# A change to a kernel

A Trainium2 kernel in raw Bass. Each change is traced through the code before it is run; then its result is given, and at the end why.

## The inputs

From the reference program:

~~~python
kernel_name = 'mk_adj_preln_d2_adj_r2_8ea906'
~~~

The reference program's inputs, by name, type and shape:

~~~text
x: float32 [2048, 256]
adj: int32 [2048, 2048]
L0_gnn_W_self: float32 [256, 256]
L0_gnn_b_self: float32 [256]
L0_gnn_W_nb: float32 [256, 256]
L0_gnn_b_nb: float32 [256]
L0_gnn_W_comb: float32 [512, 256]
L0_gnn_b_comb: float32 [256]
L1_gnn_in_W: float32 [256, 256]
L1_gnn_in_b: float32 [256]
L1_gnn_out_W: float32 [256, 256]
L1_gnn_out_b: float32 [256]
L1_gnn_r_W: float32 [256, 768]
L1_gnn_r_b: float32 [256]
L1_gnn_z_W: float32 [256, 768]
L1_gnn_z_b: float32 [256]
L1_gnn_h_W: float32 [256, 768]
L1_gnn_h_b: float32 [256]
L1_gnn_o1_W: float32 [256, 256]
L1_gnn_o1_b: float32 [256]
L1_gnn_o2_W: float32 [256, 256]
L1_gnn_o2_b: float32 [256]
~~~

## The kernel

This version passes the check below. Parts that the changes do not touch are left out, as marked.

~~~python
import concourse.bass as bass
from concourse import mybir
from contextlib import ExitStack
FP32 = mybir.dt.float32
FP16 = mybir.dt.float16
BF16 = mybir.dt.bfloat16
INT32 = mybir.dt.int32
ALU = mybir.AluOpType
ACT = mybir.ActivationFunctionType
P = 128
N = 2048
D = 256
NT = N // P
FT = D // P
NB = 4
BN = N // NB
BT = BN // P
GATES = 3 * D
KG = 6
STEPS = 5
HALF = NT // 2
M1, M2, M3, M4, M5, M6, M7 = range(7)
PLAIN = (M1, M6, M5, M2, M7, M3, M4)
EARLY = (M1, M2, M6, M5, M7, M3, M4)
LATE = (M1, M5, M2, M6, M3, M7, M4)
GATE = (M1, M5, M6, M2, M7, M3, M4)
FIRST = -2
LOADS = (M1, M6, M5, M2, M7, M3, M4)
SLOTS = 6
PARTS, AT_U2, AT_U3 = 9, 3, 9
ORDER = (0, 2, 1, 3)
LEAVES = ("L11", "L22", "L12", "L21")
SCALE = 2.0 ** 11
EPS = 1e-5
RING = 3
LEAD = 3
C_ID, C_ONE, C_END = 0, P, 2 * P
STAGE_AT = [8, 13, 14]
H2_BANKS = [6, 6, 6, 4]
H2_AT = 12
HIGH_AT = [1, 4, 8]
LOW_AT = [2, 5, 9]
TURN_AT = [4, 7, 10, 12]
WARM = 10
def graph_net(nc, x, adj, w_in, w_out, wg_t, w0_t, w_comb, w_o, cols, b_comb, o2_b, consts, out):
    ctx = ExitStack()
    with ctx:
        def sb(name, shape, dt):
            return ctx.enter_context(nc.sbuf_tensor(name, shape, dt))
        def sem(name):
            return ctx.enter_context(nc.semaphore(name))
        fused_d = nc.dram_tensor("fused_d", [P, 4, GATES], FP32, kind="Internal").ap()
        x1_d = nc.dram_tensor("x1_d", [P, NT, D], FP32, kind="Internal").ap()
        quad_d = nc.dram_tensor("quad_d", [2, 2, 7, P, HALF, BN], FP16, kind="Internal").ap()
        KB = 1024
# ... lines 56 to 58 left out
        def at(name, offset, shape, dt):
            return nc.alloc_sbuf_tensor_at(name, shape, dt, offset=slab_at + offset)
        A = at("A", 0, [P, NB, NT, BN], FP16)
        AT = at("AT", 64 * KB, [P, NB, NT, BN], FP16)
        SN = at("SN", 128 * KB, [P, NT, 2, D], FP16)
        work = at("work", 144 * KB, [P, 16384], mybir.dt.uint8)
        WG = at("WG", 160 * KB, [P, KG, GATES], FP32)
        ST = at("ST", 178 * KB, [P, FT, N], FP32)
        H = at("H", 194 * KB, [P, FT, BN], FP32)
        DR = at("DR", 198 * KB, [P, N], FP16)
# ... lines 69 to 72 left out
        LF = at("LF", 32 * KB, [P, 7, HALF, 2, P], FP16)
# ... lines 74 to 83 left out
        XS = at("XS", 152 * KB, [P, 4, BN], FP32)
# ... lines 85 to 94 left out
        TT = at("TT", 0, [P, 2, 2, BN], FP32)
        wo = at("wo", 8 * KB, [P, 2, 2 * D], FP32)
        ob = at("ob", 12 * KB, [P, D], FP32)
        cst = sb("cst", [P, C_END], FP32)
        id16 = sb("id16", [P, P], FP16)
        col = sb("col", [P, 16], FP32)
        gcol = sb("gcol", [P, 2, 6], FP32)
# ... lines 102 to 115 left out
        W12 = wflat[:, 3072:4096].rearrange("p (k n) -> p k n", k=4)
        bias0 = wflat[:, 4096:4096 + D]
        u_tmp = wflat[:, 4096 + D:4096 + 2 * D]
        mask = DR[:, :].rearrange("p (r n) -> p r n", r=4)
# ... lines 120 to 122 left out
        Hf = H[:, :, :].rearrange("p k n -> p (k n)")
        one_col = cst[:, C_ONE:C_ONE + P]
        late = [A[:, c, 8:16, :].rearrange("p t n -> p (t n)").bitcast(FP32) for c in range(4)]
        wgR = [late[w][:, 0:2 * GATES].rearrange("p (k n) -> p k n", k=2) for w in range(2)]
        b_combR = late[0][:, 2 * GATES:2 * GATES + D]
        ioR = late[2][:, 0:4 * D].rearrange("p (w j f) -> p w j f", w=2, j=2)
        w0R = late[2][:, 4 * D:8 * D].rearrange("p (j n) -> p j n", j=2)
        wcR = late[3][:, 0:4 * D].rearrange("p (j n) -> p j n", j=4)
        L0 = late[3][:, 4 * D:4 * D + 4 * P].rearrange("p (k r) -> p k r", k=4)
        h32 = AT[:, 1, :, :].rearrange("p t n -> p (t n)").bitcast(FP32).rearrange("p (t d) -> p t d", t=NT)
        scaled = AT[:, 2, :, :].rearrange("p t n -> p (t n)").bitcast(FP32)[:, 0:4 * GATES].rearrange(
            "p (w j n) -> p w j n", w=2, j=2)
        fusedS = AT[:, 3, :, :].rearrange("p t n -> p (t n)").bitcast(FP32)[:, 0:4 * GATES].rearrange(
            "p (k n) -> p k n", k=4)
        bank = [ctx.enter_context(nc.psum_tensor(f"bank{i}", [P, 512], FP32)) for i in range(8)]
        gate_bank = bank[4:8]
        ld_c, ld_w0, ld_o = sem("ld_c"), sem("ld_w0"), sem("ld_o")
        ld_w = [sem(f"ld_w_{w}") for w in ("in", "out")]
        ld_x = [sem(f"ld_x{i}") for i in range(2)]
        ld_ring = [sem(f"ld_ring{i}") for i in range(RING)]
        st_fused, st_x1, st_out = sem("st_fused"), sem("st_x1"), sem("st_out")
        id16_ready = sem("id16_ready")
        left_ready = sem("left_ready")
        fused_ready = sem("fused_ready")
        fused_out = sem("fused_out")
        w12_out = sem("w12_out")
        setup_done = sem("setup_done")
        w12_sum, gsum, gcol_out = sem("w12_sum"), sem("gsum"), sem("gcol_out")
        warm = sem("warm")
        var_ready, sqrt_ready = sem("var_ready"), sem("sqrt_ready")
        h_ready = sem("h_ready")
        h_hi, h_lo = sem("h_hi"), sem("h_lo")
        hT_ready, hT_act, hT_dve = sem("hT_ready"), sem("hT_act"), sem("hT_dve")
        conv = sem("conv")
        tr_ready = sem("tr_ready")
        at_act, at_dve = sem("at_act"), sem("at_dve")
        mask_ready, mask_used = sem("mask_ready"), sem("mask_used")
        agg_act, agg_dve = sem("agg_act"), sem("agg_dve")
        rdeg_ready = sem("rdeg_ready")
# ... lines 162 to 187 left out
        def quad(m, c, half):
            return m[:, c, :, :].rearrange("p (u h q) n -> p u h (q n)", u=2, h=2)[:, :, half, :]
        def half_banks(g):
            return bank[4 * (g % 2):4 * (g % 2) + 4]
        def x_of(n):
            return (X11, X12, X21, X22) if n >= 0 else first_X[n - FIRST]
        def xt_of(n):
            return (XT2, XT3, XT4) if n >= 0 else first_XT[n - FIRST]
        def xs_of(n):
            return XS if n >= 0 else first_XS
        def rt_of(n):
            return (RT2 if n >= 0 else first_RT2), RT3, RT4
        def bufs_of(n):
            return gate_buf if n >= 0 else first_gate
        def gate_place(n, j, op):
            return (LATE if n == FIRST + 1 and j == 0 else GATE).index(op)
        def place(n, x, op):
            return (EARLY if n % 2 == 0 and x == 0 else PLAIN).index(op)
        def act_place(n, x, what):
            return (("m1", "c11", "m5") if n % 2 == 0 and x == 0 else ("m1", "m5", "c11")).index(what)
        def leaf_tiles(p):
            return [(f, BT * (2 * p + h) + q) for f in range(2) for h in range(2) for q in range(BT)]
        @block.sync
        def _(sp):
            x_v = x.rearrange("(t p) d -> p t d", p=P)
            for w, w_half in enumerate((w_in, w_out)):
                sp.dma_start(ioR[:, w], w_half.rearrange("(j p) f -> p j f", p=P)).then_inc(ld_w[w], 16)
                sp.dma_start(wgR[w],
                             wg_t[w * D:w * D + D, :].rearrange("(k p) n -> p k n", p=P)).then_inc(ld_w[w], 16)
            for h in range(2):
                sp.dma_start(xs[:, 8 * h:8 * h + 8, :], x_v[:, 8 * h:8 * h + 8, :]).then_inc(ld_x[h], 16)
            sp.dma_start(w0R, w0_t.rearrange("(j p) n -> p j n", p=P)).then_inc(ld_w0, 16)
            sp.dma_start(wcR, w_comb.rearrange("(j p) n -> p j n", p=P)).then_inc(ld_w0, 16)
            adj_v = adj.rearrange("(b h r p) (c w) -> b c h p r w", b=NB, h=2, r=2, p=P, c=4)
            for k in range(2 * 4 * NB):
                b, c, h = k // 8, k // 2 % 4, k % 2
                if k >= RING:
                    sp.wait_ge(conv, 2 * (k - RING + 1))
# ... lines 226 to 234 left out
            for y, m in ((0, AT), (1, A)):
                for i, (op, c, half) in enumerate(((M5, 1, 0), (M6, 1, 1), (M7, 0, 0), (M4, 0, 1))):
                    sp.wait_ge(quad_sum, 4 * y + i + 1)
                    sp.dma_start(quad_d[y, 0, op].rearrange("p (u q) n -> p u (q n)", u=2),
                                 quad(m, c, half)).then_inc(sums_out[y], 16)
            sp.wait_ge(st_fused, 16)
            sp.wait_ge(sums_out[0], 16 * 4)
            own_v = [wg_t[2 * D + w * P:2 * D + w * P + P, :].rearrange("p (j f c) -> p j f c", j=3, f=2)
                     for w in range(2)]
            fused_v = fused_d.rearrange("p (w k) (j f c) -> p w j k f c", w=2, j=3, f=2)
# ... lines 245 to 248 left out
            for y, m in ((0, AT), (1, A)):
                for i, op in enumerate((M5, M6, M7, M4)):
                    o = spare[i][:, :, :] if i < 2 else quad(m, 2, i - 2)
                    sp.wait_ge(quad_sum, 8 + 4 * y + i + 1)
# ... lines 253 to 273 left out
            out_v = out.rearrange("(t p) d -> p t d", p=P)
            for b in range(NB):
                sp.wait_ge(o2_dve, 2 * (b + 1))
                sp.dma_start(out_v[:, BT * b:BT * b + BT, :], res[:, BT * b:BT * b + BT, :]).then_inc(st_out, 16)
            sp.wait_ge(st_out, 16 * NB)
        @block.gpsimd
        def _(pool):
            pool.wait_ge(ld_c, 48)
            for w in range(2):
                pool.wait_ge(ld_w[w], 32)
                for j in range(2):
                    nc.gpsimd.tensor_scalar(scaled[:, w, j, :], wgR[w][:, j, :], col[:, 2 * w + j:2 * w + j + 1], None,
                                            ALU.mult).then_inc(gsum, 1)
                pool.wait_ge(gsum, 3 * w + 2)
                nc.gpsimd.tensor_tensor(scaled[:, w, 0, :], scaled[:, w, 0, :], scaled[:, w, 1, :],
                                        ALU.add).then_inc(gsum, 1)
            pool.wait_ge(fused_out, 8)
            pool.dma_start(fused_d, fusedS).then_inc(st_fused, 16)
            for b in range(NB):
                pool.wait_ge(x1_ready, BT * (b + 1))
                pool.dma_start(x1_d[:, BT * b:BT * b + BT, :], xs[:, BT * b:BT * b + BT, :]).then_inc(st_x1, 16)
        @block.tensor
        def _(pe):
            ident = cst[:, C_ID:C_ID + P]
            def mm(o, l, r, start, stop, again=False):
                return pe.matmul(o, l, r, start=start, stop=stop, skip_group_check=again)
            pe.wait_ge(warm, 2)
            for e in range(WARM):
                mm(bank[7][:, :], idle16[:, 0:P], idle16[:, :], True, True)
            for e in range(4):
                w, f = e // 2, e % 2
                if f == 0:
                    pe.wait_ge(ld_w[w], 32)
                if e >= 2:
                    pe.wait_ge(fused_out, 2 * (e - 1))
                for part, (lo, hi) in enumerate(((0, 512), (512, GATES))):
                    for j in range(2):
                        last = mm(bank[4 + 2 * (e % 2) + part][:, 0:hi - lo], ioR[:, w, j, f * P:f * P + P],
                                  wgR[w][:, j, lo:hi], j == 0, j == 1)
                    last.then_inc(fused_ready, 1)
            def turn_h(b):
                pe.wait_ge(h_ready, b + 1)
                if b == 0:
                    pe.wait_ge(gcol_out, 1)
                else:
                    pe.wait_ge(hT_act, b)
                    pe.wait_ge(hT_dve, b)
                for f in range(FT):
                    for q in range(BT):
                        last = pe.transpose(bank[6 + f][:, q * P:q * P + P],
                                            h32[:, BT * b + q, f * P:f * P + P], ident)
                last.then_inc(hT_ready, 1)
            pe.wait_ge(ld_c, 48)
            pe.wait_ge(ld_w0, 32)
            for w in range(2):
                for i in range(2):
                    for j in range(2):
                        last = mm(bank[w][:, i * D:i * D + D], w0R[:, j, w * D + i * P:w * D + i * P + P],
                                  wcR[:, 2 * w + j, :], j == 0, j == 1)
            last.then_inc(w12_sum, 1)
            def biases():
                pe.wait_ge(left_ready, 1)
                pe.wait_ge(fused_out, 8)
                for j in range(4):
                    mm(bank[7][:, 0:D], L0[:, j, :], wcR[:, j, :], j == 0, False)
                mm(bank[7][:, 0:D], cst[0:1, C_ONE:C_ONE + P], b_combR[0:1, :], False, True)
                pe.wait_ge(gsum, 6)
                for w in range(2):
                    for t in range(6):
                        last = mm(bank[6][:, 6 * w + t:6 * w + t + 1], scaled[:, w, 0, t * P:t * P + P],
                                  cst[:, C_ONE:C_ONE + 1], True, True)
                last.then_inc(setup_done, 1)
            def turn_adj(i):
                b, m = i // NT, i % NT
                pe.wait_ge(conv, 4 * (4 * b + m // 4 + 1))
                if i == 0:
                    pe.wait_ge(id16_ready, 1)
                    pe.wait_ge(fused_out, 8)
                if i >= 3:
                    if i % 2 == 1:
                        pe.wait_ge(at_act, (i - 3) // 2 + 1)
                    else:
                        pe.wait_ge(at_dve, (i - 3) // 2 + 1)
                o = bank[3 + (i + 1) % 3][:, 0:256].bitcast(FP16)
                for q in range(BT):
                    last = pe.transpose(o[:, q * P:q * P + P], A[:, m // BT, BT * b + q, m % BT * P:m % BT * P + P], id16[:, :])
                last.then_inc(tr_ready, 1)
            def mean_sum(i):
                b, m = i // NT, i % NT
                pe.wait_ge(mask_ready, i + 1)
                if m % BT == 0 and b == 0:
                    pe.wait_ge(h_hi, m // BT + 1)
                    pe.wait_ge(h_lo, m // BT + 1)
                if m == 0 and b == 0:
                    pe.wait_ge(w12_out, 1)
                if m == 0 and b > 0:
                    pe.wait_ge(agg_act, b)
                    pe.wait_ge(agg_dve, b)
                    pe.wait_ge(rdeg_ready, b)
                mk = mask[:, i % 4, :]
                for s in range(2):
                    for f in range(FT):
                        mm(bank[f][:, :], hi_lo[:, m, s, f * P:f * P + P], mk, m == 0 and s == 0,
                           m == NT - 1 and s == 1)
                for q in range(BT):
                    last = pe.matmul(bank[2][:, BT * b + q:BT * b + q + 1], mk[:, q * P:q * P + P],
                                     one16[:, 0:1], start=(i == 0 and q == 0), stop=(m == NT - 1),
                                     skip_group_check=True)
                last.then_inc(mask_used, 1)
            def dense(b, half):
                if b == 0:
# ... lines 385 to 389 left out
                for q in (2 * half, 2 * half + 1):
# ... lines 391 to 393 left out
                    for f in range(FT):
                        mm(bank[6 + q % 2][:, 0:D], ST[:, f, n0:n0 + P], W12[:, f, :], f == 0, f == 1)
                pe.wait_ge(agg_act, b + 1)
                pe.wait_ge(agg_dve, b + 1)
                for q in (2 * half, 2 * half + 1):
                    o = bank[6 + q % 2]
                    for f in range(FT):
                        last = mm(o[:, D:2 * D], H[:, f, q * P:q * P + P], W12[:, 2 + f, :], f == 0, f == 1)
                    last.then_inc(dense_ready, 1)
            def turn_h2(b):
                pe.wait_ge(h2_ready, b + 1)
                pair = H2_BANKS[b]
                for f in range(FT):
                    for q in range(BT):
                        last = pe.transpose(bank[pair + f][:, q * P:q * P + P], h2[:, q, f * P:f * P + P], ident)
                last.then_inc(h2T_ready, 1)
            for i in range(LEAD):
                turn_adj(i)
            biases()
            for i in range(NT * NB):
                mean_sum(i)
                if i in TURN_AT:
                    turn_h(TURN_AT.index(i))
                if i % NT == H2_AT and i > NT:
                    turn_h2(i // NT - 1)
                if i + LEAD < NT * NB:
                    turn_adj(i + LEAD)
                if i % NT == NT - 1:
                    dense(i // NT, 0)
                if i % NT == 1 and i > NT:
                    dense(i // NT - 1, 1)
            def spread(b, m0, m1):
                def node_tile(m, first, end):
                    for s in range(2):
                        for f in range(FT):
                            l = SN[:, m, s, f * P:f * P + P]
                            start, stop = first and s == 0, end and s == 1
                            mm(half_banks(b)[f][:, :], l, AT[:, b, m, :], start, stop)
                            last = mm(half_banks(b)[2 + f][:, :], l, A[:, b, m, :], start, stop)
                    return last
                node_tile(m0, m0 == 0, False)
                if m0 + 1 < min(m1, NT - 1):
                    with pe.Fori(m0 + 1, min(m1, NT - 1)) as m:
                        node_tile(m, False, False)
                if m1 == NT:
                    last = node_tile(NT - 1, False, True)
                    return last
            def spread_degrees(w):
                for t in range(NT):
                    last = mm(gate_bank[t // BT][:, (t % BT) * P:(t % BT) * P + P], one16[:, :],
                              diag[:, w, t, :], True, True)
                    if t % BT == BT - 1:
                        last.then_inc(deg_ready, 1)
            def leaf(p, op, o):
                f, h = {"L11": (0, 0), "L12": (0, 1), "L22": (1, 1), "L21": (1, 0)}[op]
                for q in range(BT):
                    n0 = (2 * p + h) * BN + q * P
                    last = pe.transpose(o[:, q * P:q * P + P], ST[:, f, n0:n0 + P], ident)
                last.then_inc(leaf_ready, 1)
            def product(n, x, op, o, k0, k1):
                k = 14 * n + 7 * x + LOADS.index(op)
                b = slot[k % SLOTS]
                if k0 == 0:
                    pe.wait_ge(ld_slot[k % SLOTS], 16 * (k // SLOTS + 1))
                for t in range(k0, k1):
                    for h in range(2):
                        last = mm(o[:, :], LF[:, op, t, h, :], b[:, t, :],
                                  t == 0 and h == 0 and op in (M1, M5, M6),
                                  t == HALF - 1 and h == 1, True)
                if k1 == HALF:
                    last.then_inc(prod_ready, 1)
            def products(n, x):
                s, p = n // 2, n % 2
# ... lines 467 to 470 left out
                def second_uses(op):
                    if op == M2:
                        pe.wait_ge(prod_act, 3 * done + act_place(n, x, "m1") + 1)
                    if op == M7:
                        pe.wait_ge(prod_dve, 5 * done + 1)
                    if op == M3:
                        pe.wait_ge(prod_act, 3 * done + act_place(n, x, "m5") + 1)
                    if op == M4:
                        pe.wait_ge(prod_dve, 5 * done + 2)
# ... lines 480 to 512 left out
            def gate_group(n, j, last_step):
# ... lines 514 to 526 left out
                else:
                    third = {M1: r_state[:, 0, :], M2: r_state[:, 3, :], M3: r_state[:, 2, :],
                             M4: rt4[:, :], M5: r_state[:, 1, :], M6: rt2[:, :], M7: rt3[:, :]}
                def part(op, o, alone=False):
                    for k in range(FT):
                        mm(o[:, :], W7[:, op, j, k, :], right[op][:, k, :],
                           k == 0 and (alone or op in (M1, M5, M6)), False, True)
                    mm(o[:, :], W7[:, op, j, 2, :], third[op], False, True, True).then_inc(part_ready, 1)
                def turn_fresh():
                    if j == 0 and p == 1 and not last_step:
                        other = half_banks(g - 1)
                        pe.wait_ge(node_ready, 4 * u)
                        for e in range(4):
                            leaf(0, LEAVES[e], other[e])
# ... lines 541 to 645 left out
            def out1(b):
# ... lines 647 to 653 left out
                for o in range(2):
                    for f in range(FT):
                        last = mm(bank[2 * (b % 2) + o][:, :], wo[:, f, o * P:o * P + P],
                                  ST[:, f, b * BN:b * BN + BN], f == 0, f == 1)
                    last.then_inc(o1_ready, 1)
            def out2(b):
                pe.wait_ge(o1_act, 2 * (b + 1))
                if b == 0:
                    pe.wait_ge(value_ready, 24 * STEPS)
                if b >= 2:
                    pe.wait_ge(o2_dve, 2 * (b - 1))
                for q in range(BT):
                    for o in range(2):
                        last = mm(gate_bank[2 * (b % 2) + q // 2][:, (q % 2) * D:(q % 2) * D + D],
                                  TT[:, b % 2, o, q * P:q * P + P], wo[:, o, D:2 * D], o == 0, o == 1)
                    if q % 2 == 1:
                        last.then_inc(o2_ready, 1)
            out1(0)
            for b in range(NB):
# ... lines 673 to 676 left out
        def _(act):
            def copy(o, i, scale=1.0, **kw):
                return nc.scalar.activation(o, i, ACT.Copy, scale=scale, **kw)
            act.dma_start(cst[:, :], consts).then_inc(ld_c, 16)
            act.dma_start(col[:, :], cols).then_inc(ld_c, 16)
            act.dma_start(b_combR[0:1, :], b_comb).then_inc(ld_c, 16)
            def convert(k, r):
                b, c, h = k // 8, k // 2 % 4, k % 2
                if r == 0:
                    act.wait_ge(ld_ring[k % RING], 16 * (k // RING + 1))
                if k == 16:
                    act.wait_ge(setup_done, 1)
                    act.wait_ge(st_fused, 16)
                t = BT * b + 2 * h + r
                copy(A[:, c, t, :], ring[:, k % RING, r, :],
                     accum_out=degA[:, t, c:c + 1]).then_inc(conv, 1)
            def move_adj(i):
                b, m = i // NT, i % NT
                act.wait_ge(tr_ready, i + 1)
                if i == NT:
                    act.wait_ge(hT_ready, NB)
                    act.wait_ge(h_lo, 4)
                if i == 3 * NT:
                    act.wait_ge(st_fused, 16)
                copy(AT[:, b, m, :], bank[3 + (i + 1) % 3][:, 0:256].bitcast(FP16),
                     accum_out=degT[:, m, b:b + 1]).then_inc(at_act, 1)
            act.wait_ge(warm, 2)
            nc.scalar.activation(nrm[:, 2, 0:1], nrm[:, 3, 0:1], ACT.Sqrt)
            for e in range(4):
                for part, (lo, hi) in enumerate(((0, 512), (512, GATES))):
                    act.wait_ge(fused_ready, 2 * e + part + 1)
                    copy(fusedS[:, e, lo:hi], bank[4 + 2 * (e % 2) + part][:, 0:hi - lo],
                         1.0 / SCALE).then_inc(fused_out, 1)
            act.wait_ge(var_ready, 1)
            nc.scalar.activation(nrm[:, 1, :], nrm[:, 0, :], ACT.Sqrt).then_inc(sqrt_ready, 1)
            for k in range(2):
                for r in range(2):
                    convert(k, r)
            def high(q):
                act.wait_ge(h_ready, q + 1)
                nc.scalar.activation(hi_lo[:, BT * q:BT * q + BT, 0, :], h32[:, BT * q:BT * q + BT, :],
                                     ACT.Relu).then_inc(h_hi, 1)
            def move_h(q):
                act.wait_ge(hT_ready, q + 1)
                nc.scalar.activation(ST[:, 0, q * BN:q * BN + BN], bank[6][:, :], ACT.Relu,
                                     scale=1.0 / SCALE).then_inc(hT_act, 1)
            def combined():
                act.wait_ge(setup_done, 1)
                copy(gcol[:, :, :].rearrange("p w t -> p (w t)"), bank[6][:, 0:12])
                copy(bias0, bank[7][:, 0:D]).then_inc(gcol_out, 1)
            high(0)
            act.wait_ge(w12_sum, 1)
            for w in range(2):
                ins = copy(W12[:, 2 * w:2 * w + 2, :].rearrange("p k n -> p (k n)"), bank[w][:, :])
            ins.then_inc(w12_out, 1)
            def block_end(b):
                def sums():
                    act.wait_ge(mask_used, NT * (b + 1))
                    if b > 0:
                        act.wait_ge(h2T_ready, b)
                        act.wait_ge(sn_lo, b)
                    copy(H[:, 0, :], bank[0][:, :], 1.0 / SCALE).then_inc(agg_act, 1)
                def root():
                    act.wait_ge(var_ready, b + 2)
                    nc.scalar.activation(nrm[:, 1, 0:BT], nrm[:, 0, 0:BT], ACT.Sqrt).then_inc(sqrt_ready, 1)
                def state():
                    act.wait_ge(h2_ready, b + 1)
                    act.wait_ge(st_x1, 16 * (b + 1))
                    copy(SN[:, BT * b:BT * b + BT, 0, :], h2, SCALE).then_inc(sn_hi, 1)
                def turned():
                    act.wait_ge(h2T_ready, b + 1)
                    copy(ST[:, 0, b * BN:b * BN + BN], bank[H2_BANKS[b]][:, :]).then_inc(s_act, 1)
                return sums, root, state, turned
            for i in range(NT * NB):
                k = 2 * (i // 4 + 1) + i % 4 // 2
                if i == 0:
                    move_adj(0)
                if k < 8 * NB:
                    convert(k, i % 2)
                if i % NT == 0 and i:
                    block_end(i // NT - 1)[0]()
                if i % 2 == 0 and i:
                    move_adj(i)
                if i in HIGH_AT:
                    high(HIGH_AT.index(i) + 1)
                if i == LEAD:
                    combined()
                if i - LEAD in TURN_AT:
                    move_h(TURN_AT.index(i - LEAD))
                if i >= NT and i % NT in STAGE_AT:
                    block_end(i // NT - 1)[1 + STAGE_AT.index(i % NT)]()
            sums, root, state, turned = block_end(NB - 1)
            for stage in (sums, root, state, turned):
                stage()
            def out_pq(b):
                act.wait_ge(agg_done, b + 1)
                for f in range(FT):
                    copy(first_X[b // 2][b % 2][:, f, :], half_banks(b)[f][:, :]).then_inc(pq_act, 1)
            def leaf_first(i, order, banks):
                p, k0 = i % 2, BT * (i % 2)
                for op in order:
                    at_op = LEAVES.index(op)
                    act.wait_ge(leaf_ready, 4 * i + at_op + 1)
                    act.wait_ge(leaf_lo, 7 * i)
                    o = banks[op][:, :].rearrange("p (q n) -> p q n", q=BT)
                    copy(fresh[op][:, :, :], o).then_inc(leaf_act, 1)
                    copy(LF[:, (M1, M4, M2)[at_op], k0:k0 + BT, 0, :], o, SCALE).then_inc(leaf_hi, 1)
            def leaf_sums(i):
                k0 = BT * (i % 2)
                for count, op, m in ((2, "S2", M6), (1, "S1", M5), (3, "S3", M7), (4, "S4", M3)):
                    act.wait_ge(leaf_sum, 4 * i + count)
                    copy(LF[:, m, k0:k0 + BT, 0, :], fresh[op][:, :, :], SCALE).then_inc(leaf_hi, 1)
            def products(n, x):
                g = 5 * n + x
# ... lines 791 to 795 left out
                def take(what):
                    op, o, i = {"m1": (M1, m1, a), "m5": (M5, m5, c), "c11": (M2, x1f[:, 0, :], a)}[what]
                    act.wait_ge(prod_ready, base + place(n, x, op) + 1)
                    if what == "m5" and x == 1:
                        act.wait_ge(node_ready, 4 * (n - FIRST))
                    copy(o, i[:, :]).then_inc(prod_act, 1)
                if n % 2 == 0 and x == 0:
                    i = 2 * (n // 2) + 1
# ... lines 804 to 814 left out
            def gate_group(n, j, last_step):
# ... lines 816 to 821 left out
                act.wait_ge(part_ready, 7 * done + gate_place(n, j, M1) + 1)
                copy(m1_buf[:, g % 2, :], a[:, :]).then_inc(part_act, 1)
                act.wait_ge(part_ready, 7 * done + gate_place(n, j, M5) + 1)
                if n == FIRST and j == 1:
                    act.wait_ge(sums_out[4], 16 * 4)
                copy(buf[:, 2, :], c[:, :]).then_inc(part_act, 1)
                fresh_here = j == 0 and p == 1 and not last_step
                if fresh_here:
# ... lines 830 to 858 left out
        def _(dve):
            v = nc.vector
            chain = [0]
            def link(ins):
                chain[0] += 1
                ins.then_inc(dve_chain, 1)
                dve.wait_ge(dve_chain, chain[0])
            def row_stats(tiles, base):
                for t in tiles:
                    if base == 0 and len(tiles) == NT and t % 8 == 0:
                        dve.wait_ge(ld_x[t // 8], 16)
                    ins = v.bn_stats(stat[:, t - base, :], xs[:, t, :])
                link(ins)
            def variance(tiles, base):
                for t in tiles:
                    ins = v.bn_aggr(mv[:, t - base, :], stat[:, t - base, :])
                link(ins)
                n = len(tiles)
                v.tensor_scalar(nrm[:, 0, 0:n], mv[:, 0:n, 1], EPS, None, ALU.add).then_inc(var_ready, 1)
# ... lines 878 to 880 left out
            link(v.tensor_copy(id16[:, :], cst[:, C_ID:C_ID + P]))
            v.tensor_copy(one16[:, :], cst[:, C_ONE:C_ONE + P]).then_inc(id16_ready, 1)
            for j in range(4):
                ins = v.tensor_scalar(L0[:, j, :], one_col, col[:, 4 + j:5 + j], None, ALU.mult)
            ins.then_inc(left_ready, 1)
            row_stats(range(NT), 0)
            variance(range(NT), 0)
            def newton(n, count):
                dve.wait_ge(sqrt_ready, count)
                ve, rt, sc, rs = (nrm[:, j, 0:n] for j in range(4))
                link(v.reciprocal(sc, rt))
                link(v.tensor_tensor(sc, sc, ve, ALU.mult))
                link(v.tensor_tensor(sc, sc, rt, ALU.add))
                link(v.tensor_scalar(sc, sc, 0.5, None, ALU.mult))
                link(v.reciprocal(rs, sc))
                return rs
            rs = newton(NT, 1)
            link(v.tensor_scalar(rs, rs, SCALE, None, ALU.mult))
            def normal(q):
                for t in range(BT * q, BT * q + BT):
                    ins = v.tensor_scalar(h32[:, t, :], xs[:, t, :], mv[:, t, 0:1], nrm[:, 3, t:t + 1],
                                          ALU.subtract, ALU.mult)
                ins.then_inc(h_ready, 1)
            def low(q):
                dve.wait_ge(h_ready, q + 1)
                dve.wait_ge(h_hi, q + 1)
                v.scalar_tensor_tensor(out=hi_lo[:, BT * q:BT * q + BT, 1, :], in0=h32[:, BT * q:BT * q + BT, :],
                                       scalar=0.0, in1=hi_lo[:, BT * q:BT * q + BT, 0, :],
                                       op0=ALU.max, op1=ALU.subtract).then_inc(h_lo, 1)
            def turned_h(q):
                dve.wait_ge(hT_ready, q + 1)
                v.tensor_scalar(ST[:, 1, q * BN:q * BN + BN], bank[7][:, :], 0.0, 1.0 / SCALE,
                                ALU.max, ALU.mult).then_inc(hT_dve, 1)
# ... lines 914 to 916 left out
            def move_adj(i):
                b, m = i // NT, i % NT
                dve.wait_ge(tr_ready, i + 1)
                if i == 3 * NT + 1:
                    dve.wait_ge(st_fused, 16)
                v.tensor_scalar(AT[:, b, m, :], bank[3 + (i + 1) % 3][:, 0:256].bitcast(FP16), 1.0, None, ALU.mult,
                                ALU.add, accum_out=degT[:, m, b:b + 1]).then_inc(at_dve, 1)
            def make_mask(i):
                b, m = i // NT, i % NT
                if i % 2 == 0:
                    dve.wait_ge(at_act, i // 2 + 1)
                else:
                    dve.wait_ge(at_dve, i // 2 + 1)
                if i >= 4:
                    dve.wait_ge(mask_used, i - 3)
                v.tensor_scalar(mask[:, i % 4, :], AT[:, b, m, :], 0.0, None, ALU.is_gt).then_inc(mask_ready, 1)
            def sums(b):
                dve.wait_ge(mask_used, NT * (b + 1))
                if b > 0:
                    dve.wait_ge(h2T_ready, b)
                    dve.wait_ge(sn_hi, b)
                v.tensor_scalar(H[:, 1, :], bank[1][:, :], 1.0 / SCALE, None, ALU.mult).then_inc(agg_dve, 1)
                tiles = slice(BT * b, BT * b + BT)
                v.tensor_scalar(rdeg[:, tiles], bank[2][:, tiles], 1.0, None, ALU.max).then_inc(rdeg_ready, 1)
                dve.wait_ge(rdeg_ready, b + 1)
                link(v.reciprocal(rdeg[:, tiles], rdeg[:, tiles]))
            def residual(b, half):
                for q in (2 * half, 2 * half + 1):
                    t = BT * b + q
                    o = bank[6 + q % 2]
                    u = u_tmp[:, :]
                    dve.wait_ge(dense_ready, t + 1)
                    link(v.scalar_tensor_tensor(out=u, in0=o[:, D:2 * D], scalar=rdeg[:, t:t + 1], in1=bias0,
                                                op0=ALU.mult, op1=ALU.add))
                    link(v.tensor_tensor(u, u, o[:, 0:D], ALU.add))
                    v.scalar_tensor_tensor(out=xs[:, t, :], in0=u, scalar=0.0, in1=xs[:, t, :],
                                           op0=ALU.max, op1=ALU.add).then_inc(x1_ready, 1)
                    dve.wait_ge(x1_ready, t + 1)
            def normed(b, q0, q1):
                dve.wait_ge(dense_ready, BT * (b + 1))
                for q in range(q0, q1):
                    ins = v.tensor_scalar(h2[:, q, :], xs[:, BT * b + q, :], mv[:, q, 0:1], nrm[:, 3, q:q + 1],
                                          ALU.subtract, ALU.mult)
                if q1 == BT:
                    link(ins)
                    v.tensor_scalar(Hf, Hf, 0.0, None, ALU.max).then_inc(h2_ready, 1)
            def state(b):
                dve.wait_ge(sn_hi, b + 1)
                tiles = slice(BT * b, BT * b + BT)
                v.scalar_tensor_tensor(out=SN[:, tiles, 1, :], in0=h2, scalar=SCALE, in1=SN[:, tiles, 0, :],
                                       op0=ALU.mult, op1=ALU.subtract).then_inc(sn_lo, 1)
            def turned(b):
                dve.wait_ge(h2T_ready, b + 1)
                v.tensor_copy(ST[:, 1, b * BN:b * BN + BN], bank[H2_BANKS[b] + 1][:, :]).then_inc(s_dve, 1)
# ... lines 971 to 1014 left out
            def out_degrees(w, dst):
                for b in range(NB):
                    dve.wait_ge(deg_ready, NB * w + b + 1)
                    v.tensor_copy(dst[:, b * BN:b * BN + BN], gate_bank[b][:, :]).then_inc(deg_out, 1)
# ... lines 1019 to 1024 left out
            def out_pq(b):
                dve.wait_ge(agg_done, b + 1)
                for f in range(FT):
                    v.tensor_copy(first_X[b // 2][2 + b % 2][:, f, :], half_banks(b)[2 + f][:, :]).then_inc(pq_dve, 1)
            def leaf_sums(i, l21):
                l21 = l21[:, :].rearrange("p (q n) -> p q n", q=BT)
                l11, l12, l22, s2 = (fresh[op][:, :, :] for op in ("L11", "L12", "L22", "S2"))
                dve.wait_ge(leaf_ready, 4 * i + 4)
                dve.wait_ge(leaf_lo, 7 * i + 3)
                v.tensor_tensor(l22, l21, l22, ALU.add).then_inc(leaf_sum, 1)
                dve.wait_ge(leaf_sum, 4 * i + 1)
                v.tensor_tensor(s2, l22, l11, ALU.subtract).then_inc(leaf_sum, 1)
                dve.wait_ge(leaf_sum, 4 * i + 2)
                v.tensor_tensor(l11, l11, l21, ALU.subtract).then_inc(leaf_sum, 1)
                v.tensor_tensor(l12, l12, s2, ALU.subtract).then_inc(leaf_sum, 1)
            SPLITS = (("L11", M1), ("L22", M4), ("L12", M2), ("S2", M6), ("S1", M5), ("S3", M7), ("S4", M3))
            def leaf_low(i, first, end):
                k0 = BT * (i % 2)
                for e in range(first, end):
                    op, m = SPLITS[e]
                    dve.wait_ge(leaf_hi, 7 * i + e + 1)
                    if e < 3:
                        dve.wait_ge(leaf_act, 3 * i + e + 1)
                    else:
                        dve.wait_ge(leaf_sum, 4 * i + (2, 1, 3, 4)[e - 3])
                    v.scalar_tensor_tensor(out=LF[:, m, k0:k0 + BT, 1, :], in0=fresh[op][:, :, :], scalar=SCALE,
                                           in1=LF[:, m, k0:k0 + BT, 0, :], op0=ALU.mult,
                                           op1=ALU.subtract).then_inc(leaf_lo, 1)
            def quad_sums(p, x):
                m = (AT, A)[x]
                b11, b12, b21, b22 = (quad(m, 2 * p + c, h) for c, h in ((0, 0), (1, 0), (0, 1), (1, 1)))
                t1, t2 = (b12, b22) if p == 0 else (spare[0][:, :, :], spare[1][:, :, :])
                done = 8 * p + 4 * x
                v.tensor_tensor(t1, b12, b11, ALU.subtract).then_inc(quad_sum, 1)
                dve.wait_ge(quad_sum, done + 1)
                v.tensor_tensor(t2, b22, t1, ALU.subtract).then_inc(quad_sum, 1)
                dve.wait_ge(quad_sum, done + 2)
                v.tensor_tensor(b11, t2, b11, ALU.subtract).then_inc(quad_sum, 1)
                v.tensor_tensor(b21, b21, t2, ALU.subtract).then_inc(quad_sum, 1)
            def first_change(n):
                x11, x12, x21, x22 = x_of(n)
                v.tensor_tensor(x12[:, :, :], x12[:, :, :], x11[:, :, :], ALU.subtract).then_inc(x_ready, 1)
            def first_sums(n):
                u = n - FIRST
                x11, x12, x21, x22 = x_of(n)
                xt2, xt3, xt4 = xt_of(n)
                dve.wait_ge(x_ready, 4 * u + 1)
                v.tensor_tensor(xt2[:, :, :], x22[:, :, :], x12[:, :, :], ALU.subtract).then_inc(x_ready, 1)
                dve.wait_ge(x_ready, 4 * u + 2)
                v.tensor_tensor(xt3[:, :, :], xt2[:, :, :], x11[:, :, :], ALU.subtract).then_inc(x_ready, 1)
                v.tensor_tensor(xt4[:, :, :], x21[:, :, :], xt2[:, :, :], ALU.subtract).then_inc(x_ready, 1)
# ... lines 1076 to 1082 left out
                def taken(what):
                    dve.wait_ge(prod_act, 3 * done + act_place(n, x, what) + 1)
# ... lines 1085 to 1109 left out
            def squash_wait(n, j, i):
                dve.wait_ge(squashed, 12 * (n - FIRST) + 4 * j + i + 1)
            def state_of(n, tile):
                f, h = ((0, 0), (0, 1), (1, 1), (1, 0))[tile]
                c0 = (2 * (n % 2) + h) * BN
                return ST[:, f, c0:c0 + BN]
            def four_sums(ready, base, t1, t2, t3, t4, b11, b12, b21, b22):
                v.tensor_tensor(t1, b12, b11, ALU.subtract).then_inc(ready, 1)
                dve.wait_ge(ready, base + 1)
                v.tensor_tensor(t2, b22, t1, ALU.subtract).then_inc(ready, 1)
                dve.wait_ge(ready, base + 2)
                v.tensor_tensor(t3, t2, b11, ALU.subtract).then_inc(ready, 1)
                v.tensor_tensor(t4, b21, t2, ALU.subtract).then_inc(ready, 1)
            def own_sums(n):
                xs_, u = xs_of(n), n - FIRST
                if u >= 2:
                    dve.wait_ge(node_ready, 4 * (u - 1))
                four_sums(own_ready, 4 * u, xs_[:, 0, :], xs_[:, 1, :], xs_[:, 2, :], xs_[:, 3, :],
                          state_of(n, 0), state_of(n, 1), state_of(n, 3), state_of(n, 2))
            def reset_sums(n):
                b, u = bufs_of(n)[0], n - FIRST
                rt2, rt3, rt4 = rt_of(n)
                dve.wait_ge(rs2_ready, 4 * u + 4)
                four_sums(reset_ready, 4 * u, b[:, 1, :], rt2[:, :], rt3[:, :], rt4[:, :],
                          b[:, 0, :], b[:, 1, :], b[:, 3, :], b[:, 2, :])
            def reset_times_state(n, first, end):
                for i in range(first, end):
                    squash_wait(n, 0, i)
                    o = bufs_of(n)[0][:, ORDER[i], :]
                    v.tensor_tensor(o, o, state_of(n, ORDER[i]), ALU.mult).then_inc(rs2_ready, 1)
            def keep(n):
                u = n - FIRST
                dve.wait_ge(part_ready, 7 * (3 * u + 1) + 7)
                dve.wait_ge(rs2_ready, 4 * u + 4)
                for i in range(4):
                    squash_wait(n, 1, i)
                    s = state_of(n, ORDER[i])
                    v.scalar_tensor_tensor(out=s, in0=bufs_of(n)[1][:, ORDER[i], :], scalar=1.0, in1=s,
                                           op0=ALU.subtract, op1=ALU.mult).then_inc(kept_ready, 1)
            def renew(n, i):
                u = n - FIRST
                squash_wait(n, 2, i)
                o, s = bufs_of(n)[2][:, ORDER[i], :], state_of(n, ORDER[i])
                v.tensor_tensor(o, o, bufs_of(n)[1][:, ORDER[i], :], ALU.mult).then_inc(moved, 1)
                dve.wait_ge(moved, 4 * u + i + 1)
                dve.wait_ge(kept_ready, 4 * u + i + 1)
                v.tensor_tensor(s, o, s, ALU.subtract).then_inc(node_ready, 1)
# ... lines 1157 to 1168 left out
                def step(ins):
                    parts[0] += 1
                    ins.then_inc(part_dve, 1)
                def own_wait():
                    dve.wait_ge(part_dve, parts[0])
                def add_bias(o, i, f, nodes):
                    t = 2 * j + f
                    step(v.scalar_tensor_tensor(out=o, in0=degA_all[:, nodes], scalar=gcol[:, 0, t:t + 1],
                                                in1=i, op0=ALU.mult, op1=ALU.add))
                    own_wait()
                    return v.scalar_tensor_tensor(out=o, in0=degT_all[:, nodes], scalar=gcol[:, 1, t:t + 1],
                                                  in1=o, op0=ALU.mult, op1=ALU.add)
                def ready(op):
                    dve.wait_ge(part_ready, 7 * done + gate_place(n, j, op) + 1)
                def products_of(op):
                    return {M2: a, M3: c, M4: d if late else b, M6: b, M7: b}[op][:, :]
# ... lines 1185 to 1301 left out
def kernel(**inputs):
# ... lines 1303 to 1327 left out
    args = [nc.dram_tensor(f"in_{k}", v.shape, mybir.dt.from_np(v.dtype), kind="ExternalInput").ap()
            for k, v in arrays.items()]
    out = nc.dram_tensor("out", (N, D), FP32, kind="ExternalOutput").ap()
# ... lines 1331 to 1334 left out
~~~

## The check

Each version is built for the chip and then run in the instruction-level simulator with its race detector on. The run must end, and the outputs must be finite and agree with the reference within bounds. A version can fail by a data race, a semaphore race, a deadlock, NaN or inf, wrong values, a read of memory that it has not written, or a refusal by the build. The simulator fills memory that was never written with NaN and refuses most reads of bytes that still belong to an earlier tile.

## Change 1, to the kernel above

~~~diff
--- before.py
+++ after.py
@@ -138,6 +138,7 @@
         gate_bank = bank[4:8]
         ld_c, ld_w0, ld_o = sem("ld_c"), sem("ld_w0"), sem("ld_o")
         ld_w = [sem(f"ld_w_{w}") for w in ("in", "out")]
+        ld_wj = [sem(f"ld_w_in_rows{j}") for j in range(2)]
         ld_x = [sem(f"ld_x{i}") for i in range(2)]
         ld_ring = [sem(f"ld_ring{i}") for i in range(RING)]
         st_fused, st_x1, st_out = sem("st_fused"), sem("st_x1"), sem("st_out")
@@ -148,6 +149,7 @@
         w12_out = sem("w12_out")
         setup_done = sem("setup_done")
         w12_sum, gsum, gcol_out = sem("w12_sum"), sem("gsum"), sem("gcol_out")
+        bias_row, bias_out = sem("bias_row"), sem("bias_out")
         warm = sem("warm")
         var_ready, sqrt_ready = sem("var_ready"), sem("sqrt_ready")
         h_ready = sem("h_ready")
@@ -210,10 +212,11 @@
         @block.sync
         def _(sp):
             x_v = x.rearrange("(t p) d -> p t d", p=P)
-            for w, w_half in enumerate((w_in, w_out)):
-                sp.dma_start(ioR[:, w], w_half.rearrange("(j p) f -> p j f", p=P)).then_inc(ld_w[w], 16)
-                sp.dma_start(wgR[w],
-                             wg_t[w * D:w * D + D, :].rearrange("(k p) n -> p k n", p=P)).then_inc(ld_w[w], 16)
+            for j in range(2):
+                sp.dma_start(wgR[0][:, j, :], wg_t[j * P:j * P + P, :]).then_inc(ld_wj[j], 16)
+                sp.dma_start(ioR[:, 0, j, :], w_in[j * P:j * P + P, :]).then_inc(ld_wj[j], 16)
+            sp.dma_start(ioR[:, 1], w_out.rearrange("(j p) f -> p j f", p=P)).then_inc(ld_w[1], 16)
+            sp.dma_start(wgR[1], wg_t[D:2 * D, :].rearrange("(k p) n -> p k n", p=P)).then_inc(ld_w[1], 16)
             for h in range(2):
                 sp.dma_start(xs[:, 8 * h:8 * h + 8, :], x_v[:, 8 * h:8 * h + 8, :]).then_inc(ld_x[h], 16)
             sp.dma_start(w0R, w0_t.rearrange("(j p) n -> p j n", p=P)).then_inc(ld_w0, 16)
@@ -280,8 +283,11 @@
         def _(pool):
             pool.wait_ge(ld_c, 48)
             for w in range(2):
-                pool.wait_ge(ld_w[w], 32)
+                if w == 1:
+                    pool.wait_ge(ld_w[1], 32)
                 for j in range(2):
+                    if w == 0:
+                        pool.wait_ge(ld_wj[j], 32)
                     nc.gpsimd.tensor_scalar(scaled[:, w, j, :], wgR[w][:, j, :], col[:, 2 * w + j:2 * w + j + 1], None,
                                             ALU.mult).then_inc(gsum, 1)
                 pool.wait_ge(gsum, 3 * w + 2)
@@ -300,21 +306,26 @@
             pe.wait_ge(warm, 2)
             for e in range(WARM):
                 mm(bank[7][:, :], idle16[:, 0:P], idle16[:, :], True, True)
-            for e in range(4):
+            def fuse(e, j):
                 w, f = e // 2, e % 2
-                if f == 0:
-                    pe.wait_ge(ld_w[w], 32)
-                if e >= 2:
-                    pe.wait_ge(fused_out, 2 * (e - 1))
                 for part, (lo, hi) in enumerate(((0, 512), (512, GATES))):
-                    for j in range(2):
-                        last = mm(bank[4 + 2 * (e % 2) + part][:, 0:hi - lo], ioR[:, w, j, f * P:f * P + P],
-                                  wgR[w][:, j, lo:hi], j == 0, j == 1)
-                    last.then_inc(fused_ready, 1)
+                    last = mm(bank[4 + 2 * (e % 2) + part][:, 0:hi - lo], ioR[:, w, j, f * P:f * P + P],
+                              wgR[w][:, j, lo:hi], j == 0, j == 1)
+                    if j == 1:
+                        last.then_inc(fused_ready, 1)
+            for j in range(2):
+                pe.wait_ge(ld_wj[j], 32)
+                fuse(0, j)
+                fuse(1, j)
+            pe.wait_ge(ld_w[1], 32)
+            for e in range(2, 4):
+                pe.wait_ge(fused_out, 2 * (e - 1))
+                fuse(e, 0)
+                fuse(e, 1)
             def turn_h(b):
                 pe.wait_ge(h_ready, b + 1)
                 if b == 0:
-                    pe.wait_ge(gcol_out, 1)
+                    pe.wait_ge(bias_out, 1)
                 else:
                     pe.wait_ge(hT_act, b)
                     pe.wait_ge(hT_dve, b)
@@ -331,18 +342,19 @@
                         last = mm(bank[w][:, i * D:i * D + D], w0R[:, j, w * D + i * P:w * D + i * P + P],
                                   wcR[:, 2 * w + j, :], j == 0, j == 1)
             last.then_inc(w12_sum, 1)
-            def biases():
-                pe.wait_ge(left_ready, 1)
-                pe.wait_ge(fused_out, 8)
-                for j in range(4):
-                    mm(bank[7][:, 0:D], L0[:, j, :], wcR[:, j, :], j == 0, False)
-                mm(bank[7][:, 0:D], cst[0:1, C_ONE:C_ONE + P], b_combR[0:1, :], False, True)
-                pe.wait_ge(gsum, 6)
-                for w in range(2):
-                    for t in range(6):
-                        last = mm(bank[6][:, 6 * w + t:6 * w + t + 1], scaled[:, w, 0, t * P:t * P + P],
-                                  cst[:, C_ONE:C_ONE + 1], True, True)
-                last.then_inc(setup_done, 1)
+            pe.wait_ge(left_ready, 1)
+            pe.wait_ge(fused_out, 8)
+            for j in range(4):
+                mm(bank[7][:, 0:D], L0[:, j, :], wcR[:, j, :], j == 0, False)
+            mm(bank[7][:, 0:D], cst[0:1, C_ONE:C_ONE + P], b_combR[0:1, :], False, True).then_inc(bias_row, 1)
+            def bias_column(i):
+                if i == 0:
+                    pe.wait_ge(gsum, 6)
+                w, t = i // 6, i % 6
+                last = pe.matmul(bank[2][:, NT + i:NT + i + 1], scaled[:, w, 0, t * P:t * P + P],
+                                 cst[:, C_ONE:C_ONE + 1], start=False, stop=True, skip_group_check=True)
+                if i == 11:
+                    last.then_inc(setup_done, 1)
             def turn_adj(i):
                 b, m = i // NT, i % NT
                 pe.wait_ge(conv, 4 * (4 * b + m // 4 + 1))
@@ -409,9 +421,10 @@
                 last.then_inc(h2T_ready, 1)
             for i in range(LEAD):
                 turn_adj(i)
-            biases()
             for i in range(NT * NB):
                 mean_sum(i)
+                if i < 12:
+                    bias_column(i)
                 if i in TURN_AT:
                     turn_h(TURN_AT.index(i))
                 if i % NT == H2_AT and i > NT:
@@ -720,15 +733,16 @@
                 act.wait_ge(hT_ready, q + 1)
                 nc.scalar.activation(ST[:, 0, q * BN:q * BN + BN], bank[6][:, :], ACT.Relu,
                                      scale=1.0 / SCALE).then_inc(hT_act, 1)
-            def combined():
-                act.wait_ge(setup_done, 1)
-                copy(gcol[:, :, :].rearrange("p w t -> p (w t)"), bank[6][:, 0:12])
-                copy(bias0, bank[7][:, 0:D]).then_inc(gcol_out, 1)
+            def columns():
+                act.wait_ge(mask_used, NT)
+                copy(gcol[:, :, :].rearrange("p w t -> p (w t)"), bank[2][:, NT:NT + 12]).then_inc(gcol_out, 1)
             high(0)
             act.wait_ge(w12_sum, 1)
             for w in range(2):
                 ins = copy(W12[:, 2 * w:2 * w + 2, :].rearrange("p k n -> p (k n)"), bank[w][:, :])
             ins.then_inc(w12_out, 1)
+            act.wait_ge(bias_row, 1)
+            copy(bias0, bank[7][:, 0:D]).then_inc(bias_out, 1)
             def block_end(b):
                 def sums():
                     act.wait_ge(mask_used, NT * (b + 1))
@@ -755,12 +769,12 @@
                     convert(k, i % 2)
                 if i % NT == 0 and i:
                     block_end(i // NT - 1)[0]()
+                if i == NT:
+                    columns()
                 if i % 2 == 0 and i:
                     move_adj(i)
                 if i in HIGH_AT:
                     high(HIGH_AT.index(i) + 1)
-                if i == LEAD:
-                    combined()
                 if i - LEAD in TURN_AT:
                     move_h(TURN_AT.index(i - LEAD))
                 if i >= NT and i % NT in STAGE_AT:
~~~

### Trace

1. The hunks, in order.
- Semaphores: `ld_wj[0..1]`, `bias_row`, `bias_out` are added; `ld_w[0]` keeps its allocation.
- SP: the input half of `wgR[0]` and `ioR[:, 0]` arrives as four DMAs, two on each `ld_wj[j]`; the output half stays on `ld_w[1]`.
- Pool: for w=0 it waits on `ld_wj[j]` inside the j loop, for w=1 on `ld_w[1]`.
- PE fuse: e=0 and e=1 interleave over j in banks 4 to 7; e=2 and e=3 follow.
- PE `turn_h(0)`: waits on `bias_out` instead of `gcol_out`.
- PE `biases` is split: the row (bank 7) moves ahead of the adjacency turns; twelve columns go to `bank[2][:, 16:28]` with `start=False`.
- PE loop: `bias_column(i)` follows `mean_sum(i)` for i below 12.
- ACT: `combined` is split into an early `bias0` copy from bank 7 and `columns()`, which reads bank 2 at i == 16.

2. Do the DMAs fill the same bytes? `wgR[0][:, j, :]` is [128, 768] and takes rows j*128 to j*128+127 of `wg_t`; the old rearrange `(k p) n -> p k n` put row k*128+p at k. `ioR[:, 0, j, :]` is [128, 256] from the same rows of `w_in`. These are the same bytes. Each `ld_wj[j]` receives 16+16, and every wait asks for 32, the full total, so no partial count from one DMA can meet it. `ld_w[1]` also totals 32.

3. Does Pool still count right? For w=0: j=0 waits 32 on `ld_wj[0]`, gsum 1; j=1, gsum 2; `pool.wait_ge(gsum, 2)`; the add makes 3. For w=1: 4, 5, wait 5, add makes 6. PE's `gsum` wait of 6 is met by the last add. Pool touches SBUF only.

4. Can interleaved groups spoil each other? `fuse(0,0)` opens banks 4 and 5; `fuse(1,0)` opens banks 6 and 7; then j=1 closes 4 and 5, then 6 and 7. Every open group has its own bank, so no start clears another's written-bits. `fused_ready` increments only at j == 1: 1, 2 for e=0, 3, 4 for e=1. ACT waits `2 * e + part + 1`, in the same order. For e=2 PE waits `fused_out` 2 (banks 4 and 5 read), for e=3 it waits 4 (banks 6 and 7 read). The warm-up writes to bank 7 precede on the same PE queue, where matmuls complete in program order. This closes.

5. The bias row: PE waits `left_ready` 1 and `fused_out` 8, so bank 7 has been read by ACT. `wcR` is covered by the earlier `ld_w0` 32, `b_combR` by `ld_c` 48. The last matmul increments `bias_row`. ACT reaches its wait after `w12_out`. Could this hang? PE needs DVE's early `left_ready` and ACT's eighth `fused_out`, both before ACT's wait; `high(0)` needs `h_ready` 1 from DVE after `sqrt_ready`. No cycle appears. ACT writes `bias0` and raises `bias_out`; `turn_h(0)` at i=4 waits for it before overwriting bank 7. Bank 6 was last read before `fused_out` 8. `residual` reads `bias0` behind `dense_ready`, which PE raises after the `bias_out` wait.

6. Does the earlier write to `bias0` hit live data? It lies at `wflat[:, 4096:4352]`, directly after `W12`, which ACT writes just before. The definition of `wflat` is left out, so aliases there cannot be fully checked.

7. The columns: what do their written-bits hold? `mean_sum(0)` issues q=0 with `start=(i == 0 and q == 0)`. The Trainium skill's PSUM page says a first matmul clears the bits of the whole 2 KiB bank on the quadrants written; the output has 128 partitions, so all four. `bias_column(0)` comes after that in program order, so column 16 has a clear bit and is overwritten, not added to. Middle trip i=6: w=1, t=0, column 22, also clear. Last, i=11: column 27. All are without start, so the degree columns 0 to 15 keep their bits. Later `mean_sum` calls start nothing in bank 2. The values equal the old ones.

8. Is `setup_done` too late? ACT's `convert` waits for it at k=16, which is i=28 in `k = 2 * (i // 4 + 1)`. PE raises it after `mean_sum(11)`. Masks up to 11 need rows of k below 8, converted earlier, so there is no cycle. `scaled` in `AT[:, 2]` is overwritten from i=32, after that.

9. Reading columns: at ACT i=16, `sums()` waits `mask_used` 16, then `columns()` asks the same. `mean_sum(15)` follows `bias_column(11)` on PE, so the twelve values have landed. `gcol` has 12 values per partition, matching `[:, 16:28]`.

10. Can PE write bank 2 while ACT reads it? `mean_sum(16)` writes columns 4 to 7 and waits `agg_act` 1, `agg_dve` 1, `rdeg_ready` 1. `agg_act` is raised before `columns()`, so these do not cover the read. But it also waits `mask_ready` 17. `make_mask(16)` waits `at_act` 9, the ninth ACT move, which is `move_adj(16)`, issued after `columns()`. The Trainium skill says ScalarE's queue is strict FIFO, so the chain columns, `at_act` 9, mask 16, PE write closes the hazard.

11. Can DVE read bank 2 at the same time? `sums(0)` on DVE reads `bank[2][:, 0:4]` after `mask_used` 16; ACT reads columns 16 to 27 after the same value. If `sums(0)` precedes `make_mask(16)` on DVE, nothing orders the two reads. The PSUM page says ScalarE and VectorE reads of one bank and quadrant collide too. If `make_mask(16)` comes first, `at_act` 9 puts DVE's read after `columns()`. The DVE loop deciding this is left out. Both are reads, so the bytes themselves cannot change; the danger is the bank conflict alone.

12. `gcol` consumers: `add_bias` reads it far later; no printed line waits on `gcol_out` for DVE. ACT raises `gcol_out` before block 0's remaining stages, so a late waiter, if any, is met.

13. Weighing: loads, counts, written-bits and the waits check out on the printed lines. The riskiest access is `columns()` reading bank 2, closed against PE by `make_mask(16)` waiting on `at_act` 9; against DVE it is a read beside a read whose order is unseen. The forecast is a pass, with a bank conflict at step 11 as the main alternative.

Verdict before the run: it passes the check (chance of passing: 64 in 100).

### Result

The version failed with a data race.

~~~text
PsumBankConflict: PSUM bank conflict (core 0): Activation READ(bank2) and the earlier DVE READ(bank2) both use PSUM bank 2, partitions 0-31, and nothing orders them: the earlier instruction is DVE instruction #97 and engine Activation is only synchronized with DVE instructions through #95.
Prior Instruction I-6348 : DVE TensorScalarPtr out=[dt.float32@rdeg_set:[[16, 128], [1, 4]]] in=[dt.float32@bank2_set:[[512, 128], [1, 4]], 1] op0=AluOpType.max reverse0=False op1=AluOpType.bypass reverse1=False apply_transpose=False is_tensor_scalar_addr=False is_scalar_tensor_tensor=False is_tensor_tensor_scan=False negate_second_output=False  update:S[rdeg_ready]++1
Current Instruction I-5369 : ACT Activation wait:S[mask_used]>=16 out=[dt.float32@gcol_set:[[12, 128], [1, 12]]] in=[dt.float32@bank2_set+16:[[512, 128], [1, 12]], 0, 1, 0] func=ActivationFunctionType.Copy  update:S[gcol_out]++1
~~~

## Trying a fix

Step 11 found it: in bank 2, DVE #97 is the `rdeg` read in `sums(0)`, and the `gcol` read in `columns()` waits only for `mask_used` 16, with DVE known through #95. The repair puts the Activation read behind `rdeg_ready` 1.

~~~diff
--- before.py
+++ after.py
@@ -736,4 +736,5 @@
             def columns():
                 act.wait_ge(mask_used, NT)
+                act.wait_ge(rdeg_ready, 1)
                 copy(gcol[:, :, :].rearrange("p w t -> p (w t)"), bank[2][:, NT:NT + 12]).then_inc(gcol_out, 1)
             high(0)
~~~

`rdeg_ready` 1 rises when the DVE read completes, so the Activation read follows it. The new risk is a cycle: `move_adj(16)` now also stands behind DVE. The message calls the DVE read earlier, so `sums(0)` likely precedes `make_mask(16)`, and no cycle forms. PE stays ordered through `at_act` 9. Later increments of `rdeg_ready` follow the counted one. A hidden fault elsewhere remains possible, but a pass is likely. Chance of passing: 87 in 100.

The patched version passed the check.

The pass confirms that the added wait orders the pair and closes no cycle; the patched version was not run on a chip. It cures the fault, and all of change 1 stays. Given up is Activation's freedom to run `columns()` and `move_adj(16)` before DVE's read. The forecast guessed the left-out DVE order. The pass bears it out: `make_mask(16)` ahead of `sums(0)` would have deadlocked.

## Why change 1 failed

The deciding rule is the one on the Trainium skill's PSUM page: two engines may not be in one bank and quadrant at once, reads against reads and disjoint columns included. In the passing kernel, Activation read the `gcol` values from bank 6, so of these two reads only DVE's was in bank 2.

A chip can be harmed: the page measured a ScalarE read with a VectorE read raising `PSUM_COLLISION` and returning wrong data. Whether these two short reads overlap is not run.

The trace in hindsight. Step 11 found the exact pair and the rule, and step 13 then let the forecast pass. Step 11 left open whether `make_mask(16)` precedes `sums(0)` on DVE. The failing run answers that nothing orders the reads, and the pass of the patched version shows that `sums(0)` comes first.

Its remark "Both are reads, so the bytes themselves cannot change; the danger is the bank conflict alone" understates the hazard: the bytes in PSUM stay, but the PSUM page says that colliding reads return wrong data.

Step 13 says that "the waits check out on the printed lines", which is false for this pair: it grants itself that this is "a read beside a read whose order is unseen", and no printed wait of the failing version orders the two.

The counts in steps 2 to 4, the written-bits in step 7 and the PE chain in step 10 hold.

To carry over. When a change moves a PSUM result into a bank that another engine already uses, check that some wait orders the two engines' accesses wherever they share a 32-partition quadrant of it, reads against reads and disjoint columns included. Two readers released by the same semaphore value are not ordered by it.
